# A change to a kernel

A Trainium2 kernel in raw Bass. Each change is traced through the code before it is run; then its result is given, and at the end why.

## The inputs

The reference program's inputs, by name, type and shape:

~~~text
L0_attn_x: float32 [2, 1024, 128]
L0_attn_W_qkv_v: float32 [32, 128]
L0_attn_W_qkv_u: float32 [384, 32]
L0_attn_W_o_v: float32 [32, 128]
L0_attn_W_o_u: float32 [128, 32]
L0_ffn_gate_w: float32 [128, 32]
L0_ffn_shared_gate_w: float32 [128, 256]
L0_ffn_shared_up_w: float32 [128, 256]
L0_ffn_shared_down_w: float32 [256, 128]
L0_ffn_routed_gate_w: float32 [32, 128, 256]
L0_ffn_routed_up_w: float32 [32, 128, 256]
L0_ffn_routed_down_w: float32 [32, 256, 128]
~~~

## The kernel

This version passes the check below. Parts that the changes do not touch are left out, as marked.

~~~python
from contextlib import ExitStack
import concourse.bass as bass
from concourse import mybir
F32 = mybir.dt.float32
BF16 = mybir.dt.bfloat16
I32 = mybir.dt.int32
U32 = mybir.dt.uint32
ALU = mybir.AluOpType
ACT = mybir.ActivationFunctionType
AX_X = mybir.AxisListType.X
P = 128
BANK = 512
TILES = 16
QUADS = TILES // 4
TOKENS = TILES * P
EXPERTS = 32
INNER = 256
WROW = 3 * INNER
PAGE = P // 2
TURNS = EXPERTS
SLOTS = 2 * TURNS * PAGE
assert (TOKENS - 1) // PAGE <= TURNS
ROW = P + 4
NOWHERE = 4 * TOKENS
EPS = 1e-5
RSQRT_SEED = 0x5F3759DF
TWO_BF16_ONES = 0x3F803F80
NEWTON_STEPS = 3
HEADS = 16
HD = 8
SEQ = 1024
GH = 4
GROUPS = 2 * HEADS // GH
UNITS = 2 * GROUPS
CHUNKS = SEQ // P
QW = 512
STEPS = CHUNKS * GH
AHEAD = 8
MBLOCKS = GH * QW // P
STACKS = GROUPS // 2
Q_OF_K = (3, 2, 1)
QK_ROWS = sum(Q_OF_K) * HD
M_ROWS = 3
HALF = P // 2
SCALE = float(HD) ** -0.5
HEAD_OF_STEP = (2, 3, 0, 1)
def max_block(s):
    low_high, pair_of_tile, tile = s % 2, s // 2 % 2, s // 4
    return 2 * low_high + pair_of_tile, tile
def blocks_beside(u, c):
    at = [MBLOCKS * (u + 1) + AHEAD + 2 * c + i for i in range(2)]
    return [j for j in at if j < MBLOCKS * UNITS]
SCORE_BANKS = (4, 5, 7)
O_CHUNK, M_CHUNK = 2, 5
def bank_users():
    users = [("m", 0)]
    for u in range(UNITS):
        for c in range(CHUNKS):
            users += [("score", STEPS * u + GH * c + k) for k in range(GH)]
            if c == O_CHUNK and u:
                users.append(("o", u - 1))
            if c == M_CHUNK and u + 1 < UNITS:
                users.append(("m", u + 1))
    return users + [("o", UNITS - 1)]
USERS = bank_users()
TURN_OF = {user: i for i, user in enumerate(USERS)}
class Tally:
    def __init__(self, sem):
        self.sem, self.base, self.n = sem, 0, 0
    def done(self, ins):
        ins.then_inc(self.sem, 1)
        self.n += 1
        return self.base + self.n
def ring_signals(n, j, r):
    tiles_per_ffn = len(range(r % 4, TURNS, 4))
    return 16 * n * tiles_per_ffn + 4 * (j - r % 4)
def at_least(eng, sem, value):
    if not isinstance(value, int) or value > 0:
        eng.wait_ge(sem, value)
def build(nc, x_in, w_qkv_v, w_qkv_ut, w_o_v, w_o_ut, gate_w, sh_gate, sh_up, sh_down, r_gate, r_up, r_down, out):
    x_view = x_in.rearrange("b (t p) h -> p (b t) h", p=P)
    out_view = out.rearrange("b (t p) h -> p (b t) h", p=P)
    with ExitStack() as ctx:
        def sb(name, shape, dt=F32):
            return ctx.enter_context(nc.sbuf_tensor(name, shape, dt))
        def sem(name):
            return ctx.enter_context(nc.semaphore(name))
        rows_dram = [nc.dram_tensor(f"rows{n}", (SLOTS, ROW), F32, kind="Internal").ap() for n in range(2)]
        y_dram = [nc.dram_tensor(f"y{n}", (TOKENS, P), F32, kind="Internal").ap() for n in range(2)]
        q_dram = nc.dram_tensor("q_parts", (3, P, 2 * SEQ), BF16, kind="Internal").ap()
        k_dram = nc.dram_tensor("k_parts", (3, 2 * P, SEQ), BF16, kind="Internal").ap()
        pair = [ctx.enter_context(nc.psum_tensor(f"pair{i}", [P, 2 * BANK], F32)) for i in range(2)]
        bank = [pair[i // 2][:, i % 2 * BANK:(i % 2 + 1) * BANK] for i in range(4)]
        bank += [ctx.enter_context(nc.psum_tensor(f"bank{i}", [P, BANK], F32))[:, :] for i in range(4, 8)]
# ... lines 95 to 109 left out
        before = sb("before", [P, P], BF16)
# ... lines 111 to 149 left out
        prob = [arena[:, i * BANK:(i + 1) * BANK] for i in range(8)]
# ... lines 151 to 157 left out
        v_grp = [arena2[:, i] for i in range(2)]
# ... lines 159 to 166 left out
        oT = sb("oT", [P, QW])
# ... lines 168 to 232 left out
        prob_ready = sem("prob_ready")
        pv_done = sem("pv_done")
        oT_ready = sem("oT_ready")
# ... lines 236 to 253 left out
        def _(sp):
            for g in range(QUADS):
                sp.dma_start(xres[:, quad(g), :], x_view[:, quad(g), :]).then_inc(x_loaded[g], 16)
            for dst, src in ((gate_sb[:, :], gate_w), (w_sh[:, 0:INNER], sh_gate), (w_sh[:, INNER:2 * INNER], sh_up),
                             (w_sh[:, 2 * INNER:].rearrange("p (c h) -> p c h", c=2), sh_down.rearrange("(c p) h -> p c h", p=P)),
                             (wv_sb[:, :], w_qkv_v), (wut_sb[:, :], w_qkv_ut), (wov_sb[:, :], w_o_v), (wout_sb[:, :], w_o_ut)):
                sp.dma_start(dst, src).then_inc(small_loaded, 16)
            sp.wait_ge(consts_ready, 1)
            sp.dma_start(rows_dram[0].rearrange("(j p) r -> p j r", p=P),
                         empty_row[:, :].unsqueeze(1).broadcast_to([P, TURNS, ROW])).then_inc(prefilled[0], 16)
            w3 = w_exp[:, :].rearrange("p (e w) -> p e w", w=WROW)
            step = EXPERTS // 4
            for e in range(0, EXPERTS, step):
                sp.dma_start(w3[:, e:e + step, 0:INNER], r_gate[e:e + step].rearrange("e h i -> h e i")).then_inc(experts_loaded, 16)
                sp.dma_start(w3[:, e:e + step, INNER:2 * INNER], r_up[e:e + step].rearrange("e h i -> h e i")).then_inc(experts_loaded, 16)
                for c in range(2):
                    sp.dma_start(w3[:, e:e + step, 2 * INNER + c * P:2 * INNER + (c + 1) * P],
                                 r_down[e:e + step, c * P:(c + 1) * P, :].rearrange("e p h -> p e h")).then_inc(experts_loaded, 16)
            def ffn(n):
                sp.wait_ge(scattered, 16 * TILES * (n + 1))
                def load(j, r):
                    at_least(sp, xeT_ps, n * TURNS + j - 3)
                    at_least(sp, ids_done, n * TURNS + j - 3)
                    sp.dma_start(xe[r][:, :], rows_dram[n].rearrange("(s q) r -> s q r", s=2)[:, bass.ds(j * PAGE, PAGE), :]).then_inc(xe_loaded[r], 16)
                    if n == 0:
                        sp.dma_start(rows_dram[1][bass.ds(j * P, P), :], empty_row[:, :]).then_inc(prefilled[1], 16)
                for r in range(4):
                    load(r, r)
                with sp.Fori(1, TURNS // 4) as k:
                    for r in range(4):
                        load(4 * k + r, r)
                for i in range(4):
                    sp.wait_ge(y_stored[i], ring_signals(n + 1, i, i))
                y_view = y_dram[n].rearrange("(t p) h -> p t h", p=P)
                for g in range(QUADS):
                    sp.dma_start(y_back[:, quad(g), :], y_view[:, quad(g), :]).then_inc(y_loaded[g], 16)
            def attention():
                def store_parts(i):
                    b, half = i // 4, i % 2
                    sp.wait_ge(part2_sb, i + 1)
                    if i // 2 % 2:
                        sp.dma_start(k_dram[:, b * P:(b + 1) * P, half * QW:(half + 1) * QW].rearrange("c p t -> p c t"),
                                     part_sb[i % 4]).then_inc(parts_stored[i % 4], 16)
                    else:
                        for c in range(3):
                            dst = q_dram[c, b * HALF:(b + 1) * HALF, half * 2 * QW:(half + 1) * 2 * QW]
                            sp.dma_start(dst.rearrange("r (h t) -> r h t", t=QW), part_sb[i % 4][:, c, :])\
                                .then_inc(parts_stored[i % 4], 16)
                def load_stacks(g):
                    r = g % STACKS
                    for a in range(2):
                        row = HALF * a
                        for part, n in enumerate(Q_OF_K):
                            rows = slice(row, row + n * HD)
                            row += n * HD
                            q = q_dram[0:n, (2 * g + a) * HD:(2 * g + a + 1) * HD, :]
                            k = k_dram[part, (2 * g + a) * 2 * HD:(2 * g + a + 1) * 2 * HD, :].rearrange("(d l) t -> d (l t)", l=2)
                            sp.dma_start(q_stack[r][rows, :, :, :].rearrange("p a l t -> p (a l t)"), q).then_inc(stack_loaded[r], 16)
                            sp.dma_start(k_stack[r][rows, :, :].rearrange("p l t -> p (l t)"),
                                         k.unsqueeze(0).broadcast_to([n, HD, 2 * SEQ])).then_inc(stack_loaded[r], 16)
                def load_m(u):
                    r, half = u // 2 % STACKS, u % 2
                    sp.wait_ge(mT_ready, u + 1)
                    for a in range(2):
                        row = HALF * a + QK_ROWS
                        dst = q_stack[r][row:row + M_ROWS, half, :, :].rearrange("o l t -> o (l t)")
                        src = mT[a * 3 * MBLOCKS // 2:(a + 1) * 3 * MBLOCKS // 2, :]
                        sp.dma_start(dst, src).then_inc(m_loaded[half], 16)
                for i in range(4):
                    store_parts(i)
                sp.wait_ge(stacks_cleared, 1)
                for i in range(4):
                    sp.wait_ge(parts_stored[i], 16 * part_stores(i))
                load_stacks(0)
                load_stacks(1)
                for i in range(4, 8):
                    store_parts(i)
                load_stacks(2)
                load_m(0)
                load_stacks(3)
                for i in range(4):
                    sp.wait_ge(parts_stored[i], 32 * part_stores(i))
                for u in range(1, UNITS):
                    load_m(u)
                    done = (u - 1) // 2
                    if u % 2 and 1 <= done <= STACKS:
                        sp.wait_ge(pv_done, CHUNKS * 2 * done)
                        load_stacks(STACKS + done - 1)
            ffn(0)
            attention()
            ffn(1)
            for g in range(QUADS):
                sp.wait_ge(out_ready, g + 1)
                sp.dma_start(out_view[:, quad(g), :], xres[:, quad(g), :]).then_inc(stored, 16)
            sp.wait_ge(stored, 16 * QUADS)
        @block.gpsimd
        def _(pool):
            own = Tally(pool_own)
            nc.gpsimd.memset(empty_row[:, 0:P], 0.0)
            nc.gpsimd.memset(empty_row[:, P:ROW].bitcast(I32), NOWHERE).then_inc(consts_ready, 1)
            nc.gpsimd.memset(identf[:, :], 0.0)
            nc.gpsimd.memset(identb[:, :], 0.0)
            nc.gpsimd.memset(before[:, :], 1.0)
            nc.gpsimd.memset(onesb[:, :], 1.0)
            nc.gpsimd.memset(zeros[:, :], 0.0)
            nc.gpsimd.memset(spare_to[:, 0:1], 0.0)
            nc.gpsimd.iota(xn[:, :, P:ROW].bitcast(I32), pattern=[[P, TILES], [0, 4]], base=0, channel_multiplier=1)
            nc.gpsimd.iota(slot_tile_i[:, :], pattern=[[0, 1]], base=0, channel_multiplier=PAGE)
            w = own.done(nc.gpsimd.iota(iota_i[:, :], pattern=[[-1, EXPERTS]], base=EXPERTS, channel_multiplier=0))
            pool.wait_ge(pool_own, w)
            nc.gpsimd.affine_select(out=identf[:, :], in_=identf[:, :], compare_op=ALU.not_equal, fill=1.0,
                                    base=0, pattern=[[-1, P]], channel_multiplier=1)
# ... lines 366 to 371 left out
            def clear_stacks():
                pool.wait_ge(xn_ready, QUADS)
                pool.wait_ge(pool_own, own.done(nc.gpsimd.memset(v_all[:, :, :], 1.0)))
                for i in range(STACKS):
                    for top in (HALF // 2, HALF + HALF // 2):
                        w = own.done(nc.gpsimd.memset(k_stack[i][top:top + HALF // 2, :, :].bitcast(I32), TWO_BF16_ONES))
                        pool.wait_ge(pool_own, w)
                pool.sem_inc(stacks_cleared, 1)
            def ffn(n):
                pool.wait_ge(prefilled[n], 16 * (1, TURNS)[n])
                for t in range(TILES):
                    if t % 4 == 0:
                        pool.wait_ge(slots_ready, n * QUADS + t // 4 + 1)
                    nc.gpsimd.indirect_dma_start(
                        rows_dram[n], bass.IndirectOffsetOnAxis(slot_i[:, t:t + 1].bitcast(U32), 0),
                        xn[:, t, :], None).then_inc(scattered, 16)
                def store(j, r):
                    pool.wait_ge(y_done, n * TURNS + j + 1)
                    pool.sem_inc(stores_begun, 1)
                    nc.gpsimd.indirect_dma_start(
                        y_dram[n], bass.IndirectOffsetOnAxis(slot_token[:, r:r + 1].bitcast(U32), 0),
                        yb[r % 4][:, :], None, bounds_check=TOKENS - 1, oob_is_err=False).then_inc(y_stored[r % 4], 16)
                with pool.Fori(0, TURNS // 8) as k:
                    for r in range(8):
                        store(8 * k + r, r)
            def attention():
                pool.wait_ge(xn_ready, QUADS + 1)
                nc.gpsimd.memset(mpart[:, :], 0.0)
                for i in range(2):
                    last = nc.gpsimd.memset(arena2[:, i], 0.0)
                pool.wait_ge(pool_own, own.done(last))
                def values(g, r):
                    src = v_all[:, g, :].rearrange("p (c h d) -> p c h d", c=CHUNKS, h=GH)
                    nc.gpsimd.tensor_copy(v_grp[r][:, :, :, 0:HD + 1], src).then_inc(vgrp_ready, 1)
                def m_parts(u):
                    pool.wait_ge(smax_read, MBLOCKS * (u + 1))
                    at_least(pool, mT_ps, u)
                    m = m_of_heads(rowmax[u % 2][:, :])
                    rest = m_of_heads(mrest[:, :])
                    zero = m_of_heads(zeros[:, 0:MBLOCKS])
                    pool.wait_ge(pool_own, own.done(nc.gpsimd.tensor_tensor(mpart_of(0), zero, m, ALU.subtract)))
                    pool.wait_ge(pool_own, own.done(nc.gpsimd.tensor_tensor(rest, m, mpart_of(0), ALU.add)))
                    pool.wait_ge(pool_own, own.done(nc.gpsimd.tensor_tensor(mpart_of(1), zero, rest, ALU.subtract)))
                    pool.wait_ge(pool_own, own.done(nc.gpsimd.tensor_tensor(rest, rest, mpart_of(1), ALU.add)))
                    nc.gpsimd.tensor_tensor(mpart_of(2), zero, rest, ALU.subtract).then_inc(mparts_ready, 1)
                def rest(i):
                    pool.wait_ge(part0_sb, i + 1)
                    nc.gpsimd.tensor_tensor(rest_sb[i % 2], rest_sb[i % 2], part_sb[i % 4][:, 0, :],
                                            ALU.subtract).then_inc(rest_pool_ready, 1)
                def part2(i):
                    pool.wait_ge(part1_sb, i + 1)
                    nc.gpsimd.tensor_tensor(part_sb[i % 4][:, 2, :], rest_sb[i % 2], part_sb[i % 4][:, 1, :],
                                            ALU.subtract).then_inc(part2_sb, 1)
                for i in range(4):
                    part2(i)
                pool.wait_ge(v_sb, 2)
                values(0, 0)
                values(1, 1)
                for i in (4, 6):
                    rest(i)
                    rest(i + 1)
                    part2(i)
                    part2(i + 1)
                m_parts(0)
                pool.wait_ge(v_act_sb, 2)
                for u in range(1, UNITS):
                    m_parts(u)
                    g = u // 2 + 1
                    if u % 2 == 0 and g < GROUPS:
                        pool.wait_ge(pv_done, CHUNKS * (u - 2 + 2))
                        values(g, g % 2)
            clear_stacks()
            ffn(0)
            attention()
            ffn(1)
        @block.scalar
        def _(act):
            def xnT_out(use, g, b):
                act.wait_ge(xnT_ps, use * QUADS + g + 1)
                nc.scalar.activation(xnT[:, g * BANK:(g + 1) * BANK], b, ACT.Copy).then_inc(xnT_ready, 1)
            def transposed(use, first=0, last=QUADS):
                act.wait_ge(rstd_ready, (1, 2 + first // 2, 4)[use])
                for g in range(first, last + 1):
                    if g < last:
                        t = 4 * g + 3
                        nc.scalar.activation(xn_tile(t), xres[:, t, :], ACT.Identity, scale=rstd[:, t:t + 1],
                                             bias=shift[:, t:t + 1]).then_inc(xn_act_ready, 1)
                    if g > first:
                        xnT_out(use, g - 1, bank[(g - 1) % 2])
            def ffn(n):
                transposed(2 * n, first=n * (QUADS - 1))
                act.wait_ge(top_ready, n + 1)
                nc.scalar.activation(escore[:, :], top[:, :], ACT.Exp, scale=-1.0).then_inc(escore_ready, 1)
                for i in range(2 * QUADS):
                    act.wait_ge(shg_ps, 8 * n + i + 1)
                    at_least(act, shh_sb, 8 * n + i - 1)
                    nc.scalar.activation(silu_sb[i % 2], bank[5 * (i % 2)][:, :], ACT.Silu).then_inc(shsilu_sb, 1)
                base = n * TURNS
                def x_out(j, r):
                    act.wait_ge(xeT_ps, base + j + 1)
                    at_least(act, gu_ps, base + j - 1)
                    nc.scalar.activation(xeT[r % 2][:, :], bank[5 + r % 2][:, 0:P], ACT.Copy).then_inc(xeT_sb, 1)
                def silu(j, r):
                    act.wait_ge(gu_ps, base + j + 1)
                    at_least(act, h_done, base + j - 1)
                    nc.scalar.activation(silu_sb[r % 2][:, 0:INNER], bank[r % 2][:, 0:INNER], ACT.Silu).then_inc(silu_done, 1)
                def y_out(j, r):
                    act.wait_ge(y_ps, base + j + 1)
                    at_least(act, y_stored[r % 4], ring_signals(n, j, r))
                    nc.scalar.activation(yb[r % 4][:, :], bank[(4, 7)[r % 2]][:, 0:P], ACT.Copy).then_inc(y_done, 1)
                act.wait_ge(shh_sb, 8 * (n + 1))
                x_out(0, 0)
                def turn(j, r):
                    if not isinstance(j, int) or j + 1 < TURNS:
                        x_out(j + 1, r + 1)
                    silu(j, r)
                    if not isinstance(j, int) or j >= 3:
                        y_out(j - 3, r + 5)
                for j in range(8):
                    turn(j, j)
                with act.Fori(1, TURNS // 8 - 1) as k:
                    for r in range(8):
                        turn(8 * k + r, r)
                for j in range(TURNS - 8, TURNS):
                    turn(j, j)
                for j in range(TURNS - 3, TURNS):
                    y_out(j, j)
            def attention():
                act.wait_ge(weights_ps, 1)
                for part in range(2):
                    nc.scalar.activation(w_qkv[:, part * P:(part + 1) * P].rearrange("p (g d l) -> p g l d", g=HEADS // 2, l=2),
                                         bank[7][:, part * P:(part + 1) * P].rearrange("p (g l d) -> p g l d", l=2, d=HD), ACT.Copy)
                nc.scalar.activation(w_qkv[:, 2 * P:3 * P], bank[7][:, 2 * P:3 * P], ACT.Copy)
                nc.scalar.activation(w_out[:, :], bank[7][:, 3 * P:4 * P], ACT.Copy).then_inc(weights_sb, 1)
                transposed(1, 0, 2)
                def part0(i):
                    act.wait_ge(qk_ps, i + 1)
                    if i >= 4:
                        act.wait_ge(parts_stored[i % 4], 16 * part_stores(i))
                        act.wait_ge(part2_sb, i - 1)
                        nc.scalar.activation(rest_sb[i % 2], bank[4 + i % 4][:, :], ACT.Copy)
                    nc.scalar.activation(part_sb[i % 4][:, 0, :], bank[4 + i % 4][:, :], ACT.Copy).then_inc(part0_sb, 1)
                def part1(i):
                    if i < 4:
                        act.wait_ge(rest_ready, i + 1)
                    else:
                        act.wait_ge(rest_pool_ready, i - 3)
                    nc.scalar.activation(part_sb[i % 4][:, 1, :], rest_sb[i % 2], ACT.Copy).then_inc(part1_sb, 1)
                part0(0)
                for i in range(1, 4):
# ... lines 522 to 525 left out
                for i in (4, 6):
# ... lines 527 to 529 left out
                    part1(i + 1)
                act.wait_ge(stacks_cleared, 1)
                for i in range(2, 4):
                    act.wait_ge(v_ps, i + 1)
                    src = values_src(i)
                    for g in range(HEADS // GH):
                        ins = nc.scalar.activation(values_dst(i, g), src[:, g], ACT.Copy)
                    ins.then_inc(v_act_sb, 1)
                def m_out(u):
                    act.wait_ge(mT_ps, u + 1)
                    at_least(act, m_loaded[(u - 1) % 2], 32 * ((u + 1) // 2))
                    nc.scalar.activation(mT[:, :], ring_bank("m", u)[0:3 * MBLOCKS, 0:P // 2].bitcast(BF16), ACT.Copy).then_inc(mT_ready, 1)
                def yT_out(g):
                    act.wait_ge(yT_ps, g + 1)
                    nc.scalar.activation(xnT[:, g * BANK:(g + 1) * BANK], bank[3], ACT.Copy).then_inc(yT_ready, 1)
                def unit(u):
                    turns_left = UNITS - u
                    for c in range(CHUNKS):
                        for k in range(GH):
                            i = c * GH + k
                            act.wait_ge(score_ps, STEPS * u + i + 1)
                            at_least(act, pv_done, CHUNKS * u + c - 1)
                            nc.scalar.activation(prob[c % 2 * GH + HEAD_OF_STEP[k]], ring_bank("score", STEPS * u + i), ACT.Exp,
                                                 scale=SCALE).then_inc(prob_ready, 1)
                            if i == 2 and u:
                                sums_out(u - 1)
                            if i == GH * M_CHUNK + 4 and turns_left > 1:
                                m_out(u + 1)
                            if turns_left == 2 and i == 28:
                                yT_out(0)
                            if turns_left == 1 and i in (0, 16):
                                yT_out({0: 1, 16: 2}[i])
                            if turns_left == 1 and i in (24, 28):
                                xnT_out(2, {24: 0, 28: 1}[i], bank[3])
                def sums_out(u):
                    act.wait_ge(pv_done, CHUNKS * (u + 1))
                    at_least(act, o_ps, u)
                    nc.scalar.activation(oT[:, :], bank[6], ACT.Copy).then_inc(oT_ready, 1)
                m_out(0)
                nc.scalar.activation(escore[:, :], top[:, :], ACT.Exp)
                for i in range(4):
                    act.wait_ge(parts_stored[i], 32 * part_stores(i))
                for u in range(UNITS):
                    unit(u)
                xnT_out(2, 2, bank[3])
                sums_out(UNITS - 1)
                yT_out(QUADS - 1)
            ffn(0)
            attention()
            ffn(1)
        @block.vector
        def _(dve):
            own = Tally(dve_own)
            def after(ins):
                dve.wait_ge(dve_own, own.done(ins))
            def add_projection(g):
                rows = xres[:, quad(g), :]
                dve.wait_ge(proj_ps, g + 1)
                return nc.vector.tensor_tensor(rows, rows, bank[0].rearrange("p (t h) -> p t h", h=P), ALU.add)\
                    .then_inc(proj_added, 1)
            def statistics(first, last):
                for t in range(4 * first, 4 * last):
                    ins = nc.vector.bn_stats(stats[:, t, :], xres[:, t, :])
                after(ins)
                for t in range(4 * first, 4 * last):
                    ins = nc.vector.bn_aggr(mv[:, t, :], stats[:, t, :])
                after(ins)
            def inverse_std(first, last):
                tiles = slice(4 * first, 4 * last)
                v, r, h = var[:, tiles], rstd[:, tiles], newton[:, tiles]
                after(nc.vector.tensor_scalar(v, mv[:, tiles, 1], EPS, None, ALU.add))
                after(nc.vector.tensor_scalar(seed[:, tiles], v.bitcast(I32), 1, None, ALU.logical_shift_right))
                after(nc.vector.tensor_scalar(r.bitcast(I32), seed[:, tiles], -1.0, float(RSQRT_SEED), ALU.mult, ALU.add))
                for _ in range(NEWTON_STEPS):
                    after(nc.vector.scalar_tensor_tensor(out=h, in0=r, scalar=-0.5, in1=r, op0=ALU.mult, op1=ALU.mult))
                    after(nc.vector.tensor_tensor(h, h, v, ALU.mult))
                    after(nc.vector.scalar_tensor_tensor(out=r, in0=h, scalar=1.5, in1=r, op0=ALU.add, op1=ALU.mult))
            def rows(g, n):
                for t in range(4 * g, 4 * g + n):
                    ins = nc.vector.tensor_scalar(xn_tile(t), xres[:, t, :], mv[:, t, 0:1], rstd[:, t:t + 1],
                                                  ALU.subtract, ALU.mult)
                ins.then_inc(xn_ready, 1)
            def normalize(use, first=0, last=QUADS):
                if use == 2:
                    first = QUADS - 1
                    add_projection(first)
                    dve.wait_ge(proj_added, QUADS)
                    statistics(first, QUADS)
                elif use:
                    for g in range(first, last):
# ... lines 620 to 653 left out
                def sh_product(i):
                    dve.wait_ge(shsilu_sb, 8 * n + i + 1)
                    at_least(dve, shy_ps, 4 * n + i // 2 - 1)
                    nc.vector.tensor_tensor(h_sh[i // 2 % 2][i % 2], bank[1 + 5 * (i % 2)][:, :], silu_sb[i % 2],
                                            ALU.mult).then_inc(shh_sb, 1)
                def sh_add(q):
                    dve.wait_ge(shy_ps, 4 * n + q + 1)
                    nc.vector.scalar_tensor_tensor(out=xres[:, quad(q), :], in0=bank[7].rearrange("p (t h) -> p t h", h=P),
                                                   scalar=0.5, in1=xres[:, quad(q), :], op0=ALU.mult, op1=ALU.add)\
                        .then_inc(shy_added, 1)
# ... lines 664 to 702 left out
                def hT_out(j, r):
                    dve.wait_ge(hT_ps, base + j + 1)
                    at_least(dve, y_ps, base + j - 1)
                    nc.vector.tensor_copy(hT_sb[r % 2], bank[2 + r % 2][:, 0:INNER]).then_inc(hT_done, 1)
                def product(j, r):
                    dve.wait_ge(silu_done, base + j + 1)
                    at_least(dve, hT_ps, base + j - 1)
                    nc.vector.tensor_tensor(h_sb[r % 2], bank[r % 2][:, INNER:2 * INNER], silu_sb[r % 2][:, 0:INNER],
                                            ALU.mult).then_inc(h_done, 1)
                def ids(j, r):
                    dve.wait_ge(xe_loaded[r % 4], ring_signals(n, j, r) + 16)
                    at_least(dve, y_stored[r % 4], ring_signals(n, j, r) - 16)
                    nc.vector.tensor_copy(slot_token[:, r % 8:r % 8 + 1], xe[r % 4][:, P:P + 1].bitcast(I32)).then_inc(ids_done, 1)
                def turn(j, r):
                    product(j, r)
                    if not isinstance(j, int) or j >= 2:
                        hT_out(j - 2, r)
                    if not isinstance(j, int) or j + 1 < TURNS:
                        ids(j + 1, r + 1)
# ... lines 722 to 731 left out
            def attention():
                normalize(1, 0, 2)
                for i in range(4):
                    dve.wait_ge(part0_sb, i + 1)
                    at_least(dve, part2_sb, i - 1)
                    nc.vector.tensor_tensor(rest_sb[i % 2], bank[4 + i % 4][:, :], part_sb[i % 4][:, 0, :],
                                            ALU.subtract).then_inc(rest_ready, 1)
                dve.wait_ge(stacks_cleared, 1)
                for i in range(2):
                    dve.wait_ge(v_ps, i + 1)
                    src = values_src(i)
                    for g in range(HEADS // GH):
                        ins = nc.vector.tensor_copy(values_dst(i, g), src[:, g])
                    ins.then_inc(v_sb, 1)
                normalize(1, 2, 4)
                def row_max(j):
                    u, (h, t) = j // MBLOCKS, max_block(j % MBLOCKS)
                    dve.wait_ge(smax_ps, j + 1)
                    at_least(dve, mparts_ready, u - 1)
                    m = 4 * h + t
                    nc.vector.tensor_reduce(rowmax[u % 2][:, m:m + 1], pair[j % 2][:, :], AX_X, ALU.max).then_inc(smax_read, 1)
                def store_norm(u):
                    dve.wait_ge(o_ps, u + 1)
                    g, t0 = u // 2, 8 * (u // 8) + 4 * (u % 2)
                    o = ring_bank("o", u).rearrange("p (t h d) -> p t h d", t=4, h=GH)
                    after(nc.vector.reciprocal(rden[:, :, :], o[:, :, :, HD]))
                    at = g % STACKS * GH * HD
                    dst = xn[:, t0:t0 + 4, at:at + GH * HD].rearrange("p t (h d) -> p t h d", d=HD)
                    nc.vector.tensor_tensor(dst, o[:, :, :, 0:HD], rden[:, :, :].unsqueeze(3).broadcast_to([P, 4, GH, HD]),
                                            ALU.mult).then_inc(o_normed, 1)
                def unit(u):
                    for c in range(CHUNKS):
                        blocks = blocks_beside(u, c)
                        for j in blocks[0:1]:
                            row_max(j)
                        if c == O_CHUNK and 0 < u < UNITS - 1:
                            store_norm(u - 1)
                        for j in blocks[1:2]:
                            row_max(j)
                def residual(g):
                    add_projection(g)
                    dve.wait_ge(proj_added, g + 1)
                    statistics(g, g + 1)
                for j in range(MBLOCKS + AHEAD):
                    row_max(j)
                for u in range(UNITS):
                    unit(u)
                residual(0)
                residual(1)
                store_norm(UNITS - 2)
                inverse_std(0, 2)
                rows(0, 4)
                rows(1, 4)
                residual(2)
                inverse_std(2, 3)
                rows(2, 4)
                store_norm(UNITS - 1)
            ffn(0)
            attention()
            ffn(1)
            normalize(3)
        @block.tensor
        def _(pe):
            pe.wait_ge(consts_ready, 2)
            def transpose_rows(use, g, b):
                pe.wait_ge(xn_ready, use * QUADS + g + 1)
                if use < 2:
                    pe.wait_ge(xn_act_ready, use * QUADS + g + 1)
                elif g == QUADS - 1:
                    pe.wait_ge(xn_act_ready, 2 * QUADS + 1)
                for t in range(4):
                    ins = nc.tensor.transpose(b[:, t * P:(t + 1) * P], xn_tile(4 * g + t), identf[:, :])
                ins.then_inc(xnT_ps, 1)
            def logits(n, g):
                if n == 0 and g == 0:
                    pe.wait_ge(small_loaded, 16 * 8)
                pe.wait_ge(xnT_ready, 2 * n * QUADS + g + 1)
                for t in range(4 * g, 4 * g + 4):
                    ins = nc.tensor.matmul(bank[2][:, t * EXPERTS:(t + 1) * EXPERTS], xnT[:, t * P:(t + 1) * P], gate_sb[:, :],
                                           start=True, stop=True)
                if g == QUADS - 1:
                    ins.then_inc(logits_ready, 1)
            def ffn(n):
# ... lines 815 to 823 left out
                def sh_up(i):
                    q, c = i // 2, i % 2
                    at_least(pe, shh_sb, 8 * n + i - 1)
                    for part, b in ((0, bank[5 * c]), (INNER, bank[1 + 5 * c])):
                        ins = nc.tensor.matmul(b[:, :], w_sh[:, part + c * P:part + (c + 1) * P], xnT[:, q * BANK:(q + 1) * BANK],
                                               start=True, stop=True)
                    ins.then_inc(shg_ps, 1)
                def sh_down(q):
                    pe.wait_ge(shh_sb, 8 * n + 2 * q + 2)
                    at_least(pe, shy_added, 4 * n + q)
                    for t in range(4):
                        for c in range(2):
                            ins = nc.tensor.matmul(bank[7][:, t * P:(t + 1) * P], h_sh[q % 2][c][:, t * P:(t + 1) * P],
                                                   w_sh[:, 2 * INNER + c * P:2 * INNER + (c + 1) * P], start=(c == 0), stop=(c == 1))
                    ins.then_inc(shy_ps, 1)
# ... lines 839 to 852 left out
                pe.wait_ge(eid_ready, n + 1)
                nc.tensor.matmul(bank[4][0:1, P:2 * P], eid[:, :], identf[:, :], start=True, stop=True).then_inc(eid_row, 1)
                sh_up(4)
                sh_up(5)
# ... lines 857 to 862 left out
                def x_transpose(j, r):
                    pe.wait_ge(xe_loaded[r % 4], ring_signals(n, j, r) + 16)
                    at_least(pe, xeT_sb, base + j - 1)
                    nc.tensor.transpose(bank[5 + r % 2][:, 0:P], xe[r % 4][:, 0:P], identf[:, :]).then_inc(xeT_ps, 1)
                def weights_of(j, count):
                    _, starts = nc.values_load_multi_w_load_instructions(
                        woff[0:1, bass.ds(j, count)], engines=(mybir.EngineType.PE,), min_val=0, max_val=(EXPERTS - 1) * WROW,
                        skip_runtime_bounds_check_because="VectorE takes the minimum of the expert's number and the last one's")
                    return starts
                def gate_up(j, r, e):
                    pe.wait_ge(xeT_sb, base + j + 1)
                    at_least(pe, h_done, base + j - 1)
                    nc.tensor.matmul(bank[r % 2][0:PAGE, :], xeT[r % 2][:, 0:PAGE], w_exp[:, bass.ds(e, 2 * INNER)],
                                     start=True, stop=True)
                    nc.tensor.matmul(bank[r % 2][PAGE:P, :], xeT[r % 2][:, PAGE:P], w_exp[:, j * WROW:j * WROW + 2 * INNER],
                                     start=True, stop=True).then_inc(gu_ps, 1)
                def h_transpose(j, r):
                    pe.wait_ge(h_done, base + j + 1)
                    at_least(pe, hT_done, base + j - 1)
                    for c in range(2):
                        ins = nc.tensor.transpose(bank[2 + r % 2][:, c * P:(c + 1) * P], h_sb[r % 2][:, c * P:(c + 1) * P], identf[:, :])
                    ins.then_inc(hT_ps, 1)
                def down(j, r, e):
                    pe.wait_ge(hT_done, base + j + 1)
                    at_least(pe, y_done, base + j - 1)
                    for c in range(2):
                        at = 2 * INNER + c * P
                        nc.tensor.matmul(bank[(4, 7)[r % 2]][0:PAGE, 0:P], hT_sb[r % 2][:, c * P:c * P + PAGE],
                                         w_exp[:, bass.ds(e + at, P)], start=(c == 0), stop=(c == 1))
                        ins = nc.tensor.matmul(bank[(4, 7)[r % 2]][PAGE:P, 0:P], hT_sb[r % 2][:, c * P + PAGE:(c + 1) * P],
                                               w_exp[:, j * WROW + at:j * WROW + at + P], start=(c == 0), stop=(c == 1))
                    ins.then_inc(y_ps, 1)
# ... lines 895 to 897 left out
                def turn(j, e_down, e_next):
                    if j >= 2:
                        h_transpose(j - 2, j - 2)
                    if j + 2 < TURNS:
                        x_transpose(j + 2, j + 2)
                    if j >= 3:
                        down(j - 3, j - 3, e_down)
                    gate_up(j + 1, j + 1, e_next)
# ... lines 906 to 919 left out
            def attention():
                pe.wait_ge(y_done, TURNS)
                nc.tensor.matmul(bank[7][:, 0:3 * P], wv_sb[:, :], wut_sb[:, :], start=True, stop=True)
                nc.tensor.matmul(bank[7][:, 3 * P:4 * P], wov_sb[:, :], wout_sb[:, :], start=True, stop=True).then_inc(weights_ps, 1)
                def sequence_rows(b):
                    for g in (2 * b, 2 * b + 1):
                        at_least(pe, xnT_ready, QUADS + g - 1)
                        transpose_rows(1, g, bank[g % 2])
                def project_qk(i):
                    b, qk, half = i // 4, i // 2 % 2, i % 2
                    pe.wait_ge(xnT_ready, QUADS + 2 * b + half + 1)
                    at_least(pe, rest_ready, i - 3)
                    nc.tensor.matmul(bank[4 + i % 4][:, :], w_qkv[:, qk * P:(qk + 1) * P],
                                     xnT[:, (2 * b + half) * BANK:(2 * b + half + 1) * BANK], start=True, stop=True).then_inc(qk_ps, 1)
                def project_v(i):
                    for c in range(4):
                        t = 4 * i + c
                        ins = nc.tensor.matmul(v_bank(i)[:, c * P:(c + 1) * P], xnT[:, t * P:(t + 1) * P],
                                               w_qkv[:, 2 * P:3 * P], start=True, stop=True)
                    ins.then_inc(v_ps, 1)
# ... lines 940 to 949 left out
                def bank_free(kind, i):
                    turn = TURN_OF[kind, i] - 3
                    if turn < 0:
                        return
                    kind, i = USERS[turn]
                    if kind == "score":
                        pe.wait_ge(prob_ready, i + 1)
                    elif kind == "o":
                        pe.wait_ge(o_normed, i + 1)
                    else:
                        pe.wait_ge(mT_ready, i + 1)
                def max_scores(j, part):
                    u, (h, t) = j // MBLOCKS, max_block(j % MBLOCKS)
                    g, half, a, l = u // 2, u % 2, h // 2, h % 2
                    rows, r = slice(HALF * a, HALF * a + QK_ROWS), g % STACKS
                    if part == 0:
                        if j % (2 * MBLOCKS) == 0:
                            pe.wait_ge(stack_loaded[r], 16 * 12 * (g // STACKS + 1))
                        at_least(pe, smax_read, j - 1)
                    ins = nc.tensor.matmul(pair[j % 2][:, part * BANK:(part + 1) * BANK], q_stack[r][rows, half, l, t * P:(t + 1) * P],
                                           k_stack[r][rows, l, part * BANK:(part + 1) * BANK], start=True, stop=True)
                    if part == 1:
                        ins.then_inc(smax_ps, 1)
                def scores(u, c, k):
                    h, r, half = HEAD_OF_STEP[k], u // 2 % STACKS, u % 2
                    a, l = h // 2, h % 2
                    rows = slice(HALF * a, HALF * a + QK_ROWS + M_ROWS)
                    i = STEPS * u + GH * c + k
                    bank_free("score", i)
                    nc.tensor.matmul(ring_bank("score", i), k_stack[r][rows, l, c * P:(c + 1) * P],
                                     q_stack[r][rows, half, l, :], start=True, stop=True).then_inc(score_ps, 1)
                def weigh(u, c):
                    pe.wait_ge(prob_ready, STEPS * u + GH * (c + 1))
                    if c == 0:
                        at_least(pe, oT_ready, u)
                    for h in range(GH):
                        ins = nc.tensor.matmul(bank[6][32 * h:32 * (h + 1), :], v_grp[u // 2 % 2][:, c, h, :], prob[c % 2 * GH + h],
                                               start=(c == 0), stop=(c == CHUNKS - 1))
                    ins.then_inc(pv_done, 1)
                def o_transpose(u):
                    pe.wait_ge(oT_ready, u + 1)
                    bank_free("o", u)
                    for t in range(4):
                        ins = nc.tensor.transpose(ring_bank("o", u)[:, t * P:(t + 1) * P], oT[:, t * P:(t + 1) * P], identf[:, :])
                    ins.then_inc(o_ps, 1)
                def m_transpose(u):
                    pe.wait_ge(mparts_ready, u + 1)
                    bank_free("m", u)
                    nc.tensor.transpose(ring_bank("m", u)[:, 0:P // 2].bitcast(BF16), mpart[:, :], identb[:, :]).then_inc(mT_ps, 1)
                def out_transpose(g):
                    if g >= 2:
                        pe.wait_ge(o_normed, UNITS - QUADS + g + 1)
                    pe.wait_ge(smax_read, UNITS * MBLOCKS)
                    at_least(pe, yT_ready, g)
                    if g == QUADS - 1:
                        pe.wait_ge(xnT_ready, 2 * QUADS + g)
                    for t in range(4):
                        ins = nc.tensor.transpose(bank[3][:, t * P:(t + 1) * P], xn_tile(4 * g + t), identf[:, :])
                    ins.then_inc(yT_ps, 1)
                def project_out(g):
                    pe.wait_ge(yT_ready, g + 1)
                    at_least(pe, proj_added, g)
                    for t in range(4):
                        at = (4 * g + t) * P
                        ins = nc.tensor.matmul(bank[0][:, t * P:(t + 1) * P], xnT[:, at:at + P], w_out[:, :], start=True, stop=True)
                    ins.then_inc(proj_ps, 1)
                def next_norm(g):
                    at_least(pe, yT_ready, QUADS - 1)
                    pe.wait_ge(xnT_ready, 2 * QUADS + g)
                    transpose_rows(2, g, bank[3])
                beside = {(2, 6): [(out_transpose, 0)], (2, 7): [(project_out, 0), (out_transpose, 1)],
                          (1, 0): [(project_out, 1)], (1, 3): [(out_transpose, 2)], (1, 4): [(project_out, 2)],
                          (1, 5): [(next_norm, 0)], (1, 6): [(next_norm, 1)], (1, 7): [(next_norm, 2)]}
                def unit(u):
                    if u % 2 == 0:
                        pe.wait_ge(vgrp_ready, u // 2 + 1)
                    pe.wait_ge(m_loaded[u % 2], 32 * (u // 2 + 1))
                    def beside_scores(blocks, c, first):
                        for part in range(2):
                            for j in blocks:
                                max_scores(j, part)
                            scores(u, c, first + part)
                    for c in range(CHUNKS):
                        blocks = blocks_beside(u, c)
                        beside_scores(blocks[0:1], c, 0)
                        beside_scores(blocks[1:2], c, 2)
                        if c:
                            weigh(u, c - 1)
                        elif u:
                            weigh(u - 1, CHUNKS - 1)
                        if c == O_CHUNK and u:
                            o_transpose(u - 1)
                        if c == M_CHUNK and u + 1 < UNITS:
                            m_transpose(u + 1)
                        for work, quad_done in beside.get((UNITS - u, c), ()):
                            work(quad_done)
                for j in range(MBLOCKS):
                    for part in range(2):
                        max_scores(j, part)
                    if j in (8, 9):
                        pe.wait_ge(part0_sb, j - 1)
                        project_v(j - 6)
                pe.wait_ge(v_act_sb, 2)
                for j in range(MBLOCKS, MBLOCKS + AHEAD):
                    for part in range(2):
                        max_scores(j, part)
                    if j == MBLOCKS + 2:
                        m_transpose(0)
                for u in range(UNITS):
                    unit(u)
                weigh(UNITS - 1, CHUNKS - 1)
                logits(1, 0)
                o_transpose(UNITS - 1)
                logits(1, 1)
                out_transpose(QUADS - 1)
                project_out(QUADS - 1)
                logits(1, 2)
            ffn(0)
            attention()
            ffn(1)
_ORDER = ["x", "w_qkv_v", "w_qkv_ut", "w_o_v", "w_o_ut", "gate_w", "sh_gate", "sh_up", "sh_down", "r_gate", "r_up", "r_down"]
def kernel(L0_attn_x, L0_attn_W_qkv_v, L0_attn_W_qkv_u, L0_attn_W_o_v, L0_attn_W_o_u, L0_ffn_gate_w,
           L0_ffn_shared_gate_w, L0_ffn_shared_up_w, L0_ffn_shared_down_w, L0_ffn_routed_gate_w,
           L0_ffn_routed_up_w, L0_ffn_routed_down_w):
    import numpy as np
    import concourse.bacc as bacc
    from concourse.bass_utils import run_bass_kernel_spmd
    arrays = [L0_attn_x, L0_attn_W_qkv_v, np.asarray(L0_attn_W_qkv_u).T, L0_attn_W_o_v, np.asarray(L0_attn_W_o_u).T,
              L0_ffn_gate_w, L0_ffn_shared_gate_w, L0_ffn_shared_up_w, L0_ffn_shared_down_w, L0_ffn_routed_gate_w,
# ... lines 1079 to 1081 left out
    for name, a in zip(_ORDER, arrays):
        a = np.ascontiguousarray(a)
        given[f"in_{name}"] = a
        args.append(nc.dram_tensor(f"in_{name}", a.shape, mybir.dt.from_np(a.dtype), kind="ExternalInput").ap())
    out = nc.dram_tensor("out", given["in_x"].shape, F32, kind="ExternalOutput").ap()
# ... lines 1087 to 1089 left out
~~~

## The check

Each version is built for the chip and then run in the instruction-level simulator with its race detector on. The run must end, and the outputs must be finite and agree with the reference within bounds. A version can fail by a data race, a semaphore race, a deadlock, NaN or inf, wrong values, a read of memory that it has not written, or a refusal by the build. The simulator fills memory that was never written with NaN and refuses most reads of bytes that still belong to an earlier tile.

## Change 1, to the kernel above

~~~diff
--- before.py
+++ after.py
@@ -34,6 +34,8 @@
 UNITS = 2 * GROUPS
 CHUNKS = SEQ // P
 QW = 512
+PARTS = 2
+WEIGHED = QW // PARTS
 STEPS = CHUNKS * GH
 AHEAD = 8
 MBLOCKS = GH * QW // P
@@ -337,7 +339,7 @@
                     load_m(u)
                     done = (u - 1) // 2
                     if u % 2 and 1 <= done <= STACKS:
-                        sp.wait_ge(pv_done, CHUNKS * 2 * done)
+                        sp.wait_ge(pv_done, PARTS * CHUNKS * 2 * done)
                         load_stacks(STACKS + done - 1)
             ffn(0)
             attention()
@@ -438,7 +440,7 @@
                     m_parts(u)
                     g = u // 2 + 1
                     if u % 2 == 0 and g < GROUPS:
-                        pool.wait_ge(pv_done, CHUNKS * (u - 2 + 2))
+                        pool.wait_ge(pv_done, PARTS * CHUNKS * u)
                         values(g, g % 2)
             clear_stacks()
             ffn(0)
@@ -548,12 +550,12 @@
                         for k in range(GH):
                             i = c * GH + k
                             act.wait_ge(score_ps, STEPS * u + i + 1)
-                            at_least(act, pv_done, CHUNKS * u + c - 1)
+                            at_least(act, pv_done, PARTS * (CHUNKS * u + c - 1))
                             nc.scalar.activation(prob[c % 2 * GH + HEAD_OF_STEP[k]], ring_bank("score", STEPS * u + i), ACT.Exp,
                                                  scale=SCALE).then_inc(prob_ready, 1)
-                            if i == 2 and u:
-                                sums_out(u - 1)
-                            if i == GH * M_CHUNK + 4 and turns_left > 1:
+                            if c == 0 and k % 2 and u:
+                                sums_out(u - 1, k // 2)
+                            if i == GH * M_CHUNK + 3 and turns_left > 1:
                                 m_out(u + 1)
                             if turns_left == 2 and i == 28:
                                 yT_out(0)
@@ -561,10 +563,11 @@
                                 yT_out({0: 1, 16: 2}[i])
                             if turns_left == 1 and i in (24, 28):
                                 xnT_out(2, {24: 0, 28: 1}[i], bank[3])
-                def sums_out(u):
-                    act.wait_ge(pv_done, CHUNKS * (u + 1))
+                def sums_out(u, w):
+                    cols = slice(w * WEIGHED, (w + 1) * WEIGHED)
+                    act.wait_ge(pv_done, PARTS * CHUNKS * (u + 1) - PARTS + 1 + w)
                     at_least(act, o_ps, u)
-                    nc.scalar.activation(oT[:, :], bank[6], ACT.Copy).then_inc(oT_ready, 1)
+                    nc.scalar.activation(oT[:, cols], bank[6][:, cols], ACT.Copy).then_inc(oT_ready, 1)
                 m_out(0)
                 nc.scalar.activation(escore[:, :], top[:, :], ACT.Exp)
                 for i in range(4):
@@ -572,7 +575,8 @@
                 for u in range(UNITS):
                     unit(u)
                 xnT_out(2, 2, bank[3])
-                sums_out(UNITS - 1)
+                for w in range(PARTS):
+                    sums_out(UNITS - 1, w)
                 yT_out(QUADS - 1)
             ffn(0)
             attention()
@@ -762,12 +766,10 @@
                 def unit(u):
                     for c in range(CHUNKS):
                         blocks = blocks_beside(u, c)
-                        for j in blocks[0:1]:
+                        for j in blocks:
                             row_max(j)
                         if c == O_CHUNK and 0 < u < UNITS - 1:
                             store_norm(u - 1)
-                        for j in blocks[1:2]:
-                            row_max(j)
                 def residual(g):
                     add_projection(g)
                     dve.wait_ge(proj_added, g + 1)
@@ -978,16 +980,18 @@
                     bank_free("score", i)
                     nc.tensor.matmul(ring_bank("score", i), k_stack[r][rows, l, c * P:(c + 1) * P],
                                      q_stack[r][rows, half, l, :], start=True, stop=True).then_inc(score_ps, 1)
-                def weigh(u, c):
-                    pe.wait_ge(prob_ready, STEPS * u + GH * (c + 1))
+                def weigh(u, c, w):
+                    cols = slice(w * WEIGHED, (w + 1) * WEIGHED)
+                    if w == 0:
+                        pe.wait_ge(prob_ready, STEPS * u + GH * (c + 1))
                     if c == 0:
-                        at_least(pe, oT_ready, u)
+                        at_least(pe, oT_ready, PARTS * (u - 1) + 1 + w if u else 0)
                     for h in range(GH):
-                        ins = nc.tensor.matmul(bank[6][32 * h:32 * (h + 1), :], v_grp[u // 2 % 2][:, c, h, :], prob[c % 2 * GH + h],
-                                               start=(c == 0), stop=(c == CHUNKS - 1))
+                        ins = nc.tensor.matmul(bank[6][32 * h:32 * (h + 1), cols], v_grp[u // 2 % 2][:, c, h, :],
+                                               prob[c % 2 * GH + h][:, cols], start=(c == 0 and w == 0), stop=(c == CHUNKS - 1))
                     ins.then_inc(pv_done, 1)
                 def o_transpose(u):
-                    pe.wait_ge(oT_ready, u + 1)
+                    pe.wait_ge(oT_ready, PARTS * (u + 1))
                     bank_free("o", u)
                     for t in range(4):
                         ins = nc.tensor.transpose(ring_bank("o", u)[:, t * P:(t + 1) * P], oT[:, t * P:(t + 1) * P], identf[:, :])
@@ -1024,19 +1028,16 @@
                     if u % 2 == 0:
                         pe.wait_ge(vgrp_ready, u // 2 + 1)
                     pe.wait_ge(m_loaded[u % 2], 32 * (u // 2 + 1))
-                    def beside_scores(blocks, c, first):
-                        for part in range(2):
-                            for j in blocks:
-                                max_scores(j, part)
-                            scores(u, c, first + part)
                     for c in range(CHUNKS):
                         blocks = blocks_beside(u, c)
-                        beside_scores(blocks[0:1], c, 0)
-                        beside_scores(blocks[1:2], c, 2)
-                        if c:
-                            weigh(u, c - 1)
-                        elif u:
-                            weigh(u - 1, CHUNKS - 1)
+                        weighed = (u, c - 1) if c else (u - 1, CHUNKS - 1)
+                        for w in range(PARTS):
+                            for part in range(2):
+                                for j in blocks[w:w + 1]:
+                                    max_scores(j, part)
+                                scores(u, c, 2 * w + part)
+                            if weighed[0] >= 0:
+                                weigh(*weighed, w)
                         if c == O_CHUNK and u:
                             o_transpose(u - 1)
                         if c == M_CHUNK and u + 1 < UNITS:
@@ -1057,7 +1058,8 @@
                         m_transpose(0)
                 for u in range(UNITS):
                     unit(u)
-                weigh(UNITS - 1, CHUNKS - 1)
+                for w in range(PARTS):
+                    weigh(UNITS - 1, CHUNKS - 1, w)
                 logits(1, 0)
                 o_transpose(UNITS - 1)
                 logits(1, 1)
~~~

### Trace

1. The hunks in order.
- Constants: `PARTS = 2`, `WEIGHED = 256` columns.
- SP: the `pv_done` wait before `load_stacks` becomes 32·done.
- Pool: the `pv_done` wait before `values` (`v_grp`) becomes 16·u.
- ACT `unit`: the `pv_done` wait is doubled, `sums_out(u - 1, w)` runs after i = 1 and i = 3, `m_out` moves from i = 24 to i = 23.
- ACT `sums_out`: copies a column half of `bank[6]` to `oT`; two `oT_ready` increments per unit.
- ACT tail: two `sums_out` calls.
- DVE `unit`: both `row_max` calls precede `store_norm`.
- PE `weigh`: one column half of `bank[6]` per call, `start` only at c = 0, w = 0; `o_transpose` waits for `oT_ready` 2(u+1).
- PE `unit`: `weigh` is placed after each pair of scores.
- PE tail: two `weigh` calls.

2. Counts of `pv_done`. `weigh(u, c, w)` brings it to 16u + 2c + w + 1. UNITS is 16, so the last value is 256. SP's 32·done means units 0 to 2·done − 1 are fully weighed: done = 1 gives 32, the end of unit 1. Pool's 16u at u = 2 is 32, so group 0 has finished with `v_grp[0]` before `values(2, 0)` overwrites it. ACT's `PARTS * (CHUNKS * u + c - 1)` is 16u + 2c − 2, the value after `weigh(u, c - 2, 1)`, the last reader of the `prob` slots of that parity. For u = 1, c = 0 it is 14 = `weigh(0, 6, 1)`. All three waits name the intended events.

3. Can `prob` be read early? Only w = 0 has `pe.wait_ge(prob_ready, STEPS * u + GH * (c + 1))`. The w = 1 call stands later on the same queue, behind that wait, and the four `Exp` results of chunk c are complete by then. Each `prob` slot is 512 columns wide and `[:, cols]` stays within it.

4. Deadlock from the new order? PE in (u, c): scores k0, k1, `weigh(c - 1, 0)`, scores k2, k3, `weigh(c - 1, 1)`. `bank_free` for k0 needs the user three turns back, an `Exp` of chunk c − 1. ACT at i = 1 of unit u waits in `sums_out(u - 1, 0)` for 16u − 1 = `weigh(u - 1, 7, 0)`, which needs only `prob_ready` ≥ 32u, already given. Scores k2 and k3 need `Exp` of k3 of the chunk before and of k0, both ahead of that wait. At i = 3, `sums_out(u - 1, 1)` waits for 16u, issued after score k3. `m_out(u + 1)` after i = 23 needs `m_transpose(u + 1)`, whose `bank_free` needs the `Exp` of i = 21, and `mparts_ready`, which needs `smax_read` ≥ 16(u+2); those blocks are issued by chunk 3 of unit u (16(u+1) + 8 + 7). The score three turns after the m user is i = 26. No cycle forms. On DVE, `row_max` of both chunk-2 blocks depends on matmuls issued before `o_transpose`, so moving them ahead of `store_norm` blocks nothing.

5. Accumulation flags in `bank[6]`. Head h writes quadrant h. At c = 0, w = 0, `start` is true. The Trainium skill, "PSUM — Partial Sum Buffer", says such a matmul clears the written-bits, not the data, of the whole bank on the quadrants it writes. So the w = 1 matmul at c = 0 finds clear bits in columns 256 to 511 and overwrites; chunks 1 to 7 add in both halves. The columns are disjoint, as that idiom requires. The previous unit's w = 1 group ended at `weigh(u - 1, 7, 1)`, earlier in PE program order. The sums are right in value.

6. Who touches `bank[6]` at the turn of a unit? The accesses, for u = 1:
- PE `weigh(0, 7, 0)`: writes columns 0 to 255, `pv_done` = 15.
- PE `weigh(0, 7, 1)`: writes columns 256 to 511, `pv_done` = 16. Its guards are `if w == 0` and `if c == 0`; with w = 1, c = 7 it has no wait at all.
- ACT `sums_out(0, 0)`: `act.wait_ge(pv_done, PARTS * CHUNKS * (u + 1) - PARTS + 1 + w)` = 16 − 2 + 1 + 0 = 15, then `at_least(act, o_ps, 0)`, which emits nothing. It reads `bank[6][:, 0:256]` on all 128 partitions, so all four quadrants.

Is the read ordered against `weigh(0, 7, 1)`? The read waits for 15 only, so it need not follow that write. For the write to follow the read, PE would need a wait on something ACT signals after the copy. Between the two `weigh` calls PE waits in `max_scores` (`smax_read`, from DVE) and in `bank_free` for scores 34 and 35. The users three turns back are scores 31 and 32, giving `prob_ready` ≥ 32 and ≥ 33. ACT raises 33 at i = 0 and 34 at i = 1, both before the copy. Nothing on PE waits for `oT_ready` here. The read and the write are unordered.

7. Do disjoint columns save it? The same skill page states that a different address in the same bank and quadrant still collides, that a TensorE write against a ScalarE read raises `PSUM_COLLISION` also at disjoint columns, and that PSUM must be guarded by bank and quadrant. `weigh(0, 7, 1)` writes `bank[6][32 * h:32 * (h + 1), cols]` for h = 0 to 3, every quadrant the copy reads. This is a bank conflict, and it recurs for a middle unit (u = 8: wait 127, write to 128) and in the tail (`sums_out(15, 0)` waits 255, `weigh(15, 7, 1)` follows with no wait between).

8. The second pair. `weigh(1, 0, 0)` waits `oT_ready` ≥ 2·0 + 1 + 0 = 1, the copy of half 0. `sums_out(0, 1)` reads columns 256 to 511 after i = 3. `weigh(1, 0, 0)` also waits `prob_ready` ≥ 36, raised by the `Exp` at i = 3, just before that copy is issued. PE's scores 36 and 37 need `prob_ready` 34 and 35. So the `start` matmuls into `bank[6]` are unordered against the copy of half 1, a second conflict on the same bank. `weigh(1, 0, 1)` waits for 2 and is safe.

9. `oT` in SBUF. `o_transpose(u)` waits 2(u+1), so both halves are written before it reads. `at_least(act, o_ps, u)` holds each copy until `o_transpose(u - 1)` has read. The operands are fp32 PSUM slices read by ScalarE and 256-column matmul outputs inside one bank, all legal. No allocation grows. The bodies of `ring_bank` and `v_bank` are left out and are not changed by the diff.

10. Weighing. Counts and queue order hold, and no deadlock was found. The unordered pair of step 6 is missing its edge on every schedule and is met first, at the start of unit 1 of attention; the pair of step 8 comes a chunk later. The remaining doubt is whether the detector reports by bank when the columns are disjoint; the check lists bank conflicts among races. The forecast is a data race on `bank[6]`.

Verdict before the run: it fails with a data race (chance of passing: 14 in 100).

### Result

The version failed with a data race.

~~~text
PsumBankConflict: PSUM bank conflict (core 0): Activation READ(bank6) and the earlier PE WRITE(bank6) both use PSUM bank 6, partitions 0-31, and nothing orders them: the earlier instruction is PE instruction #626 and engine Activation is only synchronized with PE instructions through #621.
Prior Instruction I-6823 :  PE Matmult out=[dt.float32@bank6_set+256:[[512, 32], [1, 256]]] in=[dt.float32@arena_set+2304:[[4096, 128], [1, 256]], dt.float32@arena2_set+896:[[2048, 128], [1, 32]]] start_tensor_calc=False stop_tensor_calc=True tile_size=(128, 32) tile_position=(0, 0) 
Current Instruction I-1419 : ACT Activation wait:S[pv_done]>=15 out=[dt.float32@oT_set:[[512, 128], [1, 256]]] in=[dt.float32@bank6_set:[[512, 128], [1, 256]], 0, 1, 0] func=ActivationFunctionType.Copy  update:S[oT_ready]++1
~~~

## Why change 1 failed

Another version passed the same check. Against the failing version (the hunks that bear on the fault; 3 others are left out):

~~~diff
--- before.py
+++ after.py
@@ -550,11 +550,11 @@
                         for k in range(GH):
                             i = c * GH + k
                             act.wait_ge(score_ps, STEPS * u + i + 1)
-                            at_least(act, pv_done, PARTS * (CHUNKS * u + c - 1))
+                            at_least(act, pv_done, CHUNKS * u + c - 1)
                             nc.scalar.activation(prob[c % 2 * GH + HEAD_OF_STEP[k]], ring_bank("score", STEPS * u + i), ACT.Exp,
                                                  scale=SCALE).then_inc(prob_ready, 1)
-                            if c == 0 and k % 2 and u:
-                                sums_out(u - 1, k // 2)
+                            if i == 3 and u:
+                                sums_out(u - 1)
                             if i == GH * M_CHUNK + 3 and turns_left > 1:
                                 m_out(u + 1)
                             if turns_left == 2 and i == 28:
@@ -563,11 +563,10 @@
                                 yT_out({0: 1, 16: 2}[i])
                             if turns_left == 1 and i in (24, 28):
                                 xnT_out(2, {24: 0, 28: 1}[i], bank[3])
-                def sums_out(u, w):
-                    cols = slice(w * WEIGHED, (w + 1) * WEIGHED)
-                    act.wait_ge(pv_done, PARTS * CHUNKS * (u + 1) - PARTS + 1 + w)
+                def sums_out(u):
+                    act.wait_ge(pv_done, CHUNKS * (u + 1))
                     at_least(act, o_ps, u)
-                    nc.scalar.activation(oT[:, cols], bank[6][:, cols], ACT.Copy).then_inc(oT_ready, 1)
+                    nc.scalar.activation(oT[:, :], bank[6], ACT.Copy).then_inc(oT_ready, 1)
                 m_out(0)
                 nc.scalar.activation(escore[:, :], top[:, :], ACT.Exp)
                 for i in range(4):
@@ -575,8 +574,7 @@
                 for u in range(UNITS):
                     unit(u)
                 xnT_out(2, 2, bank[3])
-                for w in range(PARTS):
-                    sums_out(UNITS - 1, w)
+                sums_out(UNITS - 1)
                 yT_out(QUADS - 1)
             ffn(0)
             attention()
@@ -984,14 +982,16 @@
                     cols = slice(w * WEIGHED, (w + 1) * WEIGHED)
                     if w == 0:
                         pe.wait_ge(prob_ready, STEPS * u + GH * (c + 1))
-                    if c == 0:
-                        at_least(pe, oT_ready, PARTS * (u - 1) + 1 + w if u else 0)
+                        if c == 0:
+                            at_least(pe, oT_ready, u)
                     for h in range(GH):
                         ins = nc.tensor.matmul(bank[6][32 * h:32 * (h + 1), cols], v_grp[u // 2 % 2][:, c, h, :],
-                                               prob[c % 2 * GH + h][:, cols], start=(c == 0 and w == 0), stop=(c == CHUNKS - 1))
-                    ins.then_inc(pv_done, 1)
+                                               prob[c % 2 * GH + h][:, cols], start=(c == 0 and w == 0),
+                                               stop=(c == CHUNKS - 1 and w == PARTS - 1))
+                    if w == PARTS - 1:
+                        ins.then_inc(pv_done, 1)
                 def o_transpose(u):
-                    pe.wait_ge(oT_ready, PARTS * (u + 1))
+                    pe.wait_ge(oT_ready, u + 1)
                     bank_free("o", u)
                     for t in range(4):
                         ins = nc.tensor.transpose(ring_bank("o", u)[:, t * P:(t + 1) * P], oT[:, t * P:(t + 1) * P], identf[:, :])
~~~

The fault is in `sums_out(u, w)`. For u = 0, w = 0, `PARTS * CHUNKS * (u + 1) - PARTS + 1 + w` gives 16 − 2 + 1 = 15, the `pv_done>=15` of I-1419. `weigh(0, 7, 0)` raises that value, so ScalarE may copy columns 0 to 255 of `bank[6]` while `weigh(0, 7, 1)` writes columns 256 to 511.

I-6823 is that call's h = 0 matmul: offset `+256`, `stop_tensor_calc=True`, and `arena_set+2304` = 4·512 + 256. It has no wait, since `if w == 0` and `if c == 0` are both false.

The rule comes from the Trainium skill, "PSUM — Partial Sum Buffer": two engines on one bank and quadrant collide even at disjoint columns. The message agrees. A chip would be harmed whenever the two overlap, with status 1004 and wrong reads (not run).

The original kernel was safe because its copy waited for the whole bank. The repair restores that and cures the fault. `if w == PARTS - 1:` raises `pv_done` only after both halves, and `sums_out(u)` waits for `CHUNKS * (u + 1)` before one full copy. `at_least(pe, oT_ready, u)` holds the next `start` matmul until that copy ends.

The trace in hindsight. Step 6 decided it: it computed the wait value 15 and found no edge to `weigh(0, 7, 1)`, the pair the message names. Step 7 supplied the bank-and-quadrant rule. Step 10 has a false remark: the check does not list bank conflicts among races, it names only a data race and a semaphore race; the run shows that a bank conflict is counted as a data race.

The result settles the doubt of step 10: the detector reports by bank even when the columns are disjoint. The second conflict, step 8, follows from the code, but no run shows it (not run). The passing version lacks it, since `at_least(pe, oT_ready, u)` covers the single whole-bank copy. Step 9 named `ring_bank` and `v_bank` as left out, and the finding did not rest on them.

To carry over. When a change splits a PSUM bank into column halves with a semaphore count per half, check each ScalarE or VectorE read of one half against TensorE's writes to the other half. Both halves share the bank and quadrant, so they need an order between them.
